# A change to a kernel

A Trainium2 kernel in raw Bass. Each change is traced through the code before it is run; then its result is given, and at the end why.

## The inputs

From the reference program:

~~~python
kernel_name = 'mk_xattn_ffn_d1_seqx_r2_6bf6b0'
~~~

The reference program's inputs, by name, type and shape:

~~~text
x: float32 [32, 512, 512]
ctx_1024: float32 [32, 512, 512]
L0_ffn_W_exp: float32 [512, 2048]
L0_ffn_b_exp: float32 [2048]
L0_ffn_up_weights: float32 [11, 1024, 2, 2]
L0_ffn_up_bias: float32 [2048]
L0_ffn_down_weights: float32 [11, 1024, 2, 2]
L0_ffn_W_con: float32 [2048, 512]
L0_ffn_b_con: float32 [512]
L0_ffn_down_bias: float32 [512]
~~~

## The kernel

This version passes the check below. Parts that the changes do not touch are left out, as marked.

~~~python
import concourse.bass as bass
from concourse import mybir
from contextlib import ExitStack
def xattn_ffn_program(nc, x_in, ctx_in, w_exp, b_exp, up_w, up_bias, down_w, w_con, b_con, down_bias, out):
    f32 = mybir.dt.float32
    f32r = mybir.dt.float32r
    i32 = mybir.dt.int32
    ALU = mybir.AluOpType
    ACT = mybir.ActivationFunctionType
    P = 128
    B, S, D = x_in.shape
    H = w_exp.shape[1]
    KD = D // P
    KH = H // P
    LOW = 7
    HIGH = up_w.shape[0] - LOW
    PAIRS = KH // 2
    E = P // KH
    R = P // E
    G = 4
    Q = 32
    J = 4
    T = B * S // (J * P)
    STEPS_PER_BATCH = S // (Q * J)
    DECAY = 0.9
    EPS = 1e-5
    U = T // 2
    NP = KH // 2
    NM = 7
    RING = 8
    PER = NP * NM
    NX = 16
# ... lines 33 to 44 stand in the diff
    W1_ORDER = (1, 0)
    NPRE = len(W1_ORDER)
    def token_rows(a):
        return a.rearrange("b s d -> (b s) d").rearrange("(g t j i) d -> g t i j d", g=G, t=T, j=J, i=Q)
    x_rows, ctx_rows, out_rows = token_rows(x_in), token_rows(ctx_in), token_rows(out)
# ... lines 50 to 56 stand in the diff
        def sb(name, shape, dt=f32, stack=es):
            return stack.enter_context(nc.sbuf_tensor(name, shape, dt))
        def sem(name):
            return es.enter_context(nc.semaphore(name))
        fold = ExitStack()
        wexp = sb("wexp", [P, KD, H], stack=fold)
        WT = sb("WT", [P, KH, D], stack=fold)
        wcon = sb("wcon", [P, KH, D], stack=fold)
        Z = sb("Z", [P, KH, D], stack=fold)
        HX = sb("HX", [P, 2, R, P], stack=fold)
        LX = sb("LX", [P, 2, KH, P], stack=fold)
        half = sb("half", [P, KH * P // 2], stack=fold)
        sel = sb("sel", [P, HIGH + 2, 2, P], stack=fold)
        fold.close()
        over = ExitStack()
        W1f = sb("W1f", [P, KH, KD, P], stack=over)
        w1_first = sb("w1_first", [P, 3, 2, 2 * P], f32r, stack=over)
        sb("gap_wt", [P, 20 * P], stack=over)
# ... lines 75 to 85 left out
        w2x = sb("w2x", [P, 4, 2, D], f32r, stack=sums)
        sums.close()
        folded = ExitStack()
        low_folded = sb("low_folded", [P, KH, D], stack=folded)
        folded.close()
        early = ExitStack()
        w2s = sb("w2s", [P, KH, D], f32r, stack=early)
# ... lines 93 to 96 left out
        w1r = sb("w1r", [P, RING, 2, 2 * P], f32r)
        w2r = sb("w2r", [P, 2, 2, 2, D], f32r)
        g32 = sb("g32", [P, 4, J * P])
        st = sb("st", [P, 3, J * P])
        late_top = sb("late_top", [P, D])
        xop = sb("xop", [P, NM, 2, 2, J * P], f32r)
        xs1 = sb("x1", [P, 2 * J, D])
        late_low = sb("late_low", [P, D])
        xs = [sb("x0", [P, 2 * J, D]), xs1]
        kv = sb("kv", [P, J, D])
        kvT = sb("kvT", [P, D // Q, Q])
        decay = sb("decay", [P, D])
        bias_row = sb("bias_row", [P, D])
        ident = sb("ident", [P, P])
        scr = sb("scr", [P, 8 * P])
        carry = sb("carry", [P, D // Q])
# ... lines 113 to 127 left out
        same_e = scr[:, 128:128 + E]
# ... lines 129 to 135 left out
        high_half = scr[:, 640:640 + R * KH // 2]
        high_full = scr[:, 768:768 + R * KH]
# ... lines 138 to 141 left out
        def rank_major(a):
            return a.rearrange("p (e r) -> p r e", e=E)
        def flat(a):
            return a.rearrange("p a b -> p (a b)")
        low_src = [flat(Z[:, 0:8, :]), flat(wcon[:, 8:16, :])]
        low_parts = [csrc_a[:, :], csrc_b[:, :]]
        low_rows = [a.rearrange("k (s n) -> k s n", s=2)
                    for a in (Z[0:KH, 8, 0:4 * P], flat(LX[:, 1, 0:4, :])[0:KH])]
        low_lanes = [flat(a)[0:KH, 0:6 * P].rearrange("k (n m) -> k n m", m=P)
                     for a in (Z[:, 14:16, :], wcon[:, 0:2, :])]
        top_src = [flat(Z[:, 10:12, :]), flat(WT[:, 8:10, :])]
        top_parts = [parts_up[:, :], csrc_a[:, 8 * P:16 * P]]
        top_choice = flat(HX[:, 0, 0:8, :]).rearrange("p (o b m) -> p o b m", o=4, b=2)
        part_choice = flat(HX[:, 0, 8:12, :]).rearrange("p (s b m) -> p s b m", s=2, b=2)
        high_src = [flat(HX[:, 1, 0:8, :]), flat(HX[:, 1, 8:16, :])]
        ps = [es.enter_context(nc.psum_tensor(f"ps{i}", [P, 512], f32)) for i in range(8)]
        ps_a, ps_b, ps_c, ps_yb = ps[0:4]
# ... lines 159 to 166 stand in the diff
        bias_loaded = sem("bias_loaded")
        wexp_loaded = [sem(f"wexp_loaded{c}") for c in range(4)]
        wcon_loaded = [sem("wcon_low_loaded"), sem("wcon_high_loaded")]
        x_loaded = [sem("xa_loaded"), sem("xb_loaded")]
        ctx_loaded = [sem("ctxa_loaded"), sem("ctxb_loaded")]
        out_stored = sem("out_stored")
        last_stored = sem("last_stored")
        ident_zero = sem("ident_zero")
        ident_ready = sem("ident_ready")
        sel_zero = sem("sel_zero")
        sel_ready = sem("sel_ready")
        const_ready = sem("const_ready")
        const_base = sem("const_base")
        neg_ready = sem("neg_ready")
        mask_ready = sem("mask_ready")
        sel_rounded = sem("sel_rounded")
        parts_zeroed = [sem("parts_up_zeroed"), sem("parts_dn_zeroed")]
# ... lines 184 to 195 left out
        fold_made = sem("fold_made")
# ... lines 197 to 217 left out
        w1_stored = [[sem(f"w1_stored{i}_{g}") for g in range(len(GROUPS))] for i in range(2)]
# ... lines 219 to 243 left out
        xhi_ready = sem("xhi_ready")
        xlo_ready = sem("xlo_ready")
# ... lines 246 to 271 left out
        FOLD += [("high_up", r, "act") for r in range(12, R)]
        FOUR = len(FOLD)
        FOLD += [("turn_high", q, "act") for q in range(R // 4)]
        FOLD += [("high_dn", r, "act") for r in range(R)]
        FOLD += [("tokens", i, "act") for i in range(J)]
        FOLD += [("bias_low", 0, "act")]
# ... lines 278 to 286 left out
        def wait_kept(eng, kind, i):
            who, count = kept_count[fold_at(kind, i)]
            eng.wait_ge(fold_kept[who], count)
        def fold_at(kind, i):
            return [(a, b) for a, b, _ in FOLD].index((kind, i))
# ... lines 292 to 331 left out
            return top_src[dn][0:4].rearrange("q (x b) -> q b x", b=2)
        TOP_PLACE = ((4, 0, 1, 2), (0, 1, 2, 3))
        TOPS = len(TOP_PLACE[0])
        TOP_FREED = (None, PARTED[0] - 1, PARTED[0], LOWS - 1)
        def w1_columns(w, r):
            return w[:, :, :, r * E:(r + 1) * E].rearrange("p k c e -> p c k e")
        def kept(kind, i, bank):
            whole = bank[:, :]
            if kind == "WT":
                return WT[:, i, :], whole
            if kind == "low_up":
                return low_folded[:, i, :], whole
            if kind == "high_up":
                return w1_columns(W1f, i), whole.rearrange("p (c k e) -> p c k e", c=KD, e=E)
            if kind == "bcol":
                return bcol, whole[:, 0:2 * KH]
            if kind == "bias_low":
                return bias_by_block, bank[0:KH, 0:P]
            if kind == "bias_turn":
                return yb, whole[:, 0:KH]
            if kind == "turn_high":
                return HX[:, 1, 4 * i:4 * i + 4, :].rearrange("p a b -> p (a b)"), whole
            if kind == "high_dn":
                return Z[:, i, :], whole
            if kind == "turn_low":
                return LX[:, 1, 4 * i:4 * i + 4, :].rearrange("p a (r e) -> p a r e", e=E),\
                    whole.rearrange("p (a e r) -> p a r e", a=4, e=E)
            assert kind == "tokens"
            return raw[:, i // J, :, :].rearrange("p c (g j i) -> p c g j i", g=G, j=J)[:, :, :, i % J, :],\
                whole.rearrange("p (c g i) -> p c g i", c=KD, g=G)
        def w2_slot(i):
            slot = W2_USE[i][0]
            if slot in W2_W1F:
                return w2s[:, W2_W1F[slot]:W2_W1F[slot] + 2, :]
            if slot in W2_DIRECT:
                par, kk = W2_DIRECT[slot]
                return w2r[:, par, kk, :, :]
            if slot == W2_APART:
                return w2s[:, 1:NP + 2:NP, :]
            return w2x[:, W2_NEXT_X[slot], :, :]
        def w2_space_free(eng, i):
            slot, use = W2_USE[i]
            if use:
                eng.wait_ge(w2_stored[slot], use * NX)
            elif slot in W2_W1F and W2_W1F[slot] % NP >= NPRE:
                eng.wait_ge(late_stored, 2 * NX)
            elif slot in W2_W1F:
                eng.wait_ge(w1_lo, NG * (W2_W1F[slot] % NP + 1))
            elif slot == W2_APART:
                eng.wait_ge(w1_lo, NG)
            elif slot == 5:
                eng.wait_ge(w1_lo, NG * (NPRE - 1))
            elif slot == 12:
                eng.wait_ge(w1_lo, NG * NPRE)
        def wait_w2_stored(eng, k):
            slot, use = W2_USE[W2_ORDER.index(k)]
            eng.wait_ge(w2_stored[slot], (use + 1) * NX)
        def w1_stage(n, g):
            m0, m1 = GROUPS[g]
            if n % 2:
                return w1r[:, m0:m1, :, :]
# ... lines 393 to 395 left out
            return xop[:, pos, :, :, :].rearrange("p v c n -> p (v c n)").rearrange("p (m a n) -> p m a n", m=4, a=2)\
                [:, first:first + m1 - m0, :, :]
        def w1_store_of(n, g):
            return w1_stored[n % 2][g], n // 2
# ... lines 400 to 412 left out
        def late_in_slot(slot, before=PER):
            return len([n for n in range(NPRE * NM, before) if n % RING == slot])
        def ctx_rows_of(h):
            return raw[:, 1, :, :] if h else kv[:, :, :]
        def x_source(m):
            h, c = ((0, 0), (0, 2), (0, 0), (0, 0), (1, 0), (1, 2), (0, 2))[m]
            return raw[:, h, c:c + 2, :]
# ... lines 420 to 435 left out
        def load_high(eng, weights, dn):
            for b in range(HIGH):
                rows, off, n = src_place(b)
                top = KH >> (b + 1)
                src = weights[LOW + b].rearrange("(i l e n) x y -> i e l (n x y)", i=top, e=E, n=R)
                dst = high_src[dn][0:rows, off:off + n].rearrange("q (l n) -> q l n", l=1 << b)
                for i in range(top):
                    eng.dma_start(dst[i * E:(i + 1) * E], src[i]).then_inc(high_loaded[dn], NX)
# ... lines 444 to 450 left out
        def move_xT(eng, h, q, moved):
            for g in range(G):
                eng.dma_start(raw[Q * q:Q * q + Q, h, :, g * P:(g + 1) * P],
                              turned_out[Q * g:Q * g + Q, :, q, :]).then_inc(moved, NX)
        @block.sync
        def _(sp):
# ... lines 457 to 460 left out
            def load_wexp(q):
                part = slice(q * H // 4, (q + 1) * H // 4)
# ... lines 463 to 469 left out
            for k in range(KH):
                who, count = kept_count[fold_at("low_up", k)]
# ... lines 472 to 474 left out
            up_src = up_dram.rearrange("k (e r) d -> (k e) (r d)", e=E)
            sp.wait_ge(up_stored, KH * NX)
            for q in range(4):
                cols = slice(q * R * D // 4, (q + 1) * R * D // 4)
                sp.dma_start(flat(Z[:, :, :])[:, cols], up_src[:, cols]).then_inc(z_loaded[q], NX)
            load_tokens(raw[:, 1, :, :], 0, ctx_rows, 1, ctx_loaded[1])
            wcon_src = w_con.rearrange("(k e r) d -> (k e) (r d)", e=E, r=R)
            sp.wait_ge(coef_spread, spread_count(1, LOWS - 1))
            for part in range(2):
                cols = slice(part * R * D // 2, (part + 1) * R * D // 2)
                sp.dma_start(flat(wcon[:, :, :])[:, cols], wcon_src[:, cols]).then_inc(wcon_loaded[part], NX)
            def load_w1(n, slot):
                sp.dma_start(w1r[:, slot, :, :].rearrange("p a n -> p (a n)").bitcast(f32), w1_dram[n])\
                  .then_inc(w1_loaded[slot], NX)
            def load_w2(p, first=False):
                if first:
                    for k in (p - 2, p + NP - 2, p, p + NP):
# ... lines 492 to 500 stand in the diff
                    m0, m1 = GROUPS[g]
                    sp.wait_ge(w1_lo, NG * n + g + 1)
                    sp.dma_start(w1_dram[p * NM + m0:p * NM + m1].rearrange("m p n -> p m n"),
                                 w1_stage(n, g).rearrange("p m a n -> p m (a n)").bitcast(f32))\
                      .then_inc(w1_store_of(n, g)[0], NX)
            def store_w2(i):
                k = W2_ORDER[i]
                who, count = kept_count[fold_at("low_dn", i)]
                sp.wait_ge(fold_kept[who], count)
                to, src = w2_dram[k % NP, :, k // NP], w2_slot(i)
                if W2_USE[i][0] != W2_APART:
                    to, src = to.rearrange("p a d -> p (a d)"), src.rearrange("p a d -> p (a d)")
                sp.dma_start(to, src.bitcast(f32)).then_inc(w2_stored[W2_USE[i][0]], NX)
            wait_kept(sp, "high_up", R - 1)
            for half_of in range(2):
# ... lines 516 to 529 stand in the diff
            store_w1(1)
            for i in range(5):
                store_w2(i)
            def load_late(p):
                if p == NPRE:
                    sp.wait_ge(late_stored, 2 * NX)
                    sp.wait_ge(gelu_bias_ready, 1)
                else:
                    sp.wait_ge(late_lo_ready, late_number(p, 0) - 1)
                cols = slice((p - NPRE) * D, (p - NPRE + 1) * D)
                sp.dma_start(late_top[:, :], late_dram[0][:, cols]).then_inc(late_loaded, NX)
                sp.dma_start(late_low[:, :], late_dram[1][:, cols]).then_inc(late_loaded, NX)
            def store_late(p, ms):
                for m in ms:
                    n = p * NM + m
                    sp.wait_ge(late_lo_ready, late_number(p, m))
                    sp.dma_start(w1_dram[n], w1r[:, n % RING, :, :].rearrange("p a n -> p (a n)").bitcast(f32))\
                      .then_inc(late_kept[n % RING], NX)
# ... lines 548 to 570 left out
            def body(u, par, first, last):
                go = not last
                if u == 1:
                    for slot in range(RING):
                        sp.wait_ge(late_kept[slot], late_in_slot(slot) * NX)
                for p in range(NP):
# ... lines 577 to 579 left out
                    for m in range(NM):
# ... lines 581 to 586 left out
                        if first and p == 0 and m == 0:
                            for stored in (*w1_stored[0], w1_stored[1][0]):
                                sp.wait_ge(stored, NPRE // 2 * NX)
                        if first and p == 0 and m == 2:
                            sp.wait_ge(w1_stored[1][2], NPRE // 2 * NX)
                        if first and p == 0 and m in (2, 3, 4):
                            store_w2(3 + m)
                        if first and p == 0 and m == 4:
                            sp.wait_ge(fold_made, fold_at("tokens", 2 * J - 1) + 1)
                            load_tokens(kv, 0, ctx_rows, u * 2 + 2, ctx_loaded[0])
                        if first and p == 0 and m == NM - 1:
                            sp.wait_ge(w1_stored[1][1], NPRE // 2 * NX)
# ... lines 599 to 604 left out
                        if go and p == int(first) and m == (2 if first else NM - 1):
                            sp.wait_ge(xlo_ready, (u + 1) * NM)
# ... lines 607 to 609 left out
                        if go and p == 1 and m == 5:
                            if first:
                                for slot in W2_NEXT_X:
                                    sp.wait_ge(w2_stored[slot], NX)
                            load_x(u + 1, 1 - par)
                        if go and p == 4 and m < G:
                            if m == 0:
                                sp.wait_ge(xlo_ready, (u + 1) * NM)
# ... lines 618 to 633 left out
        def _(pool):
# ... lines 635 to 646 left out
            def choose_high(b):
                top = KH >> (b + 1)
                for bit in range(2):
                    v = sel[0:E * top, b, bit, :].rearrange("q (i t l e) -> q i t l e", t=2, l=1 << b, e=E)[:, :, bit]
                    nc.gpsimd.affine_select(out=v, in_=v, compare_op=ALU.not_equal, fill=1.0, base=0,
                                            pattern=[[-E, top], [0, 1 << b], [-1, E]], channel_multiplier=1)\
# ... lines 653 to 675 left out
            pool.wait_ge(fold_made, fold_at("low_up", KH - 1) + 1)
            nc.gpsimd.memset(top_parts[1].bitcast(f32), 0.0).then_inc(top_zeroed, 1)
            def high_matrix(dn):
# ... lines 679 to 682 left out
                nc.gpsimd.tensor_tensor(
                    out=HX[:, dn, :, :].rearrange("p r (k e) -> p r k e", e=E),
                    in0=high_full.rearrange("p (r k) -> p r k", r=R).unsqueeze(3).to_broadcast([P, R, KH, E]),
                    in1=same_e.unsqueeze(1).unsqueeze(1).to_broadcast([P, R, KH, E]), op=ALU.mult)\
# ... lines 687 to 706 left out
            def weight_sums(n):
# ... lines 708 to 715 left out
                nc.gpsimd.tensor_tensor(out=s2, in0=s1, in1=a11, op=ALU.subtract).then_inc(wsum_ready, 1)
                nc.gpsimd.tensor_tensor(out=s3, in0=a11, in1=a21, op=ALU.subtract).then_inc(wsum_ready, 1)
                pool.wait_ge(wsum_ready, 4 * n + 3)
                nc.gpsimd.tensor_tensor(out=s4, in0=a12, in1=s2, op=ALU.subtract).then_inc(wsum_ready, 1)
# ... lines 720 to 742 left out
            wait_kept(pool, "high_up", R - 1)
# ... lines 744 to 771 left out
            def late_sums(p):
# ... lines 773 to 779 left out
                nc.gpsimd.tensor_tensor(out=s2, in0=s1, in1=a11, op=ALU.subtract).then_inc(late_summed, 1)
                nc.gpsimd.tensor_tensor(out=s3, in0=a11, in1=a21, op=ALU.subtract).then_inc(late_summed, 1)
                pool.wait_ge(late_summed, 4 * i + 3)
                nc.gpsimd.tensor_tensor(out=s4, in0=a12, in1=s2, op=ALU.subtract).then_inc(late_summed, 1)
            def late_lo(p, ms):
                for m in ms:
                    slot = (p * NM + m) % RING
                    pool.wait_ge(late_hi_ready, late_number(p, m))
                    nc.gpsimd.tensor_tensor(out=w1r[:, slot, 1, :], in0=late_source(m),
                                            in1=w1r[:, slot, 0, :].bitcast(f32), op=ALU.subtract)\
# ... lines 790 to 836 left out
        def _(act):
# ... lines 838 to 841 left out
            def fold_step(kind, i):
                n = fold_at(kind, i)
                bank = fold_bank(n)
                if kind == "low_dn":
                    act.wait_ge(fold_made, n + 1)
                    w2_space_free(act, i)
                    act.activation(w2_slot(i)[:, 0, :], bank[:, :], ACT.Copy).then_inc(hi_split, 1)
                elif FOLD[n][2] == "act":
                    act.wait_ge(fold_made, n + 1)
                    act.activation(*kept(kind, i, bank), ACT.Copy).then_inc(fold_kept["act"], 1)
# ... lines 852 to 854 left out
            def coefs_hi(dn, stage):
                act.wait_ge(low_loaded[dn], LOW_LOADS * NX)
                act.wait_ge(parts_zeroed[dn], 1)
                act.activation(low_part(dn, stage, 0), low_whole(dn, stage), ACT.Copy).then_inc(coef_hi, 1)
            def normalise(j):
                act.wait_ge(shift_step, 3)
                act.wait_ge(x1_ready, J)
                act.activation(kv[:, j, :], xs[0][:, j, :], ACT.Identity, bias=shift[:, 0, j:j + 1],
                               scale=rstd2[:, j:j + 1]).then_inc(xn_ready, 1)
            def weights_hi(n, groups=range(NG)):
                if n == 0:
                    wait_kept(act, "high_up", R - 1)
                if n == 1:
                    act.wait_ge(top_spread, 2 * TOPS)
                for g in groups:
                    if g == 2:
                        act.wait_ge(wsum_ready, 4 * n + 4)
                    stored, count = w1_store_of(n, g)
                    wait(act, stored, count * NX)
                    act.activation(w1_stage(n, g)[:, :, 0, :], w1_group(n, g), ACT.Copy).then_inc(w1_hi, 1)
# ... lines 875 to 883 stand in the diff
                elif m == 5:
                    if first:
                        wait_kept(act, "tokens", 2 * J - 1)
                    else:
# ... lines 888 to 894 stand in the diff
                act.activation(top_part(dn, 0), top_whole(dn), ACT.Copy).then_inc(coef_hi, 1)
            act.wait_ge(ident_ready, 1)
            act.activation(scr[:, 1016:1024], ident[:, 0:8], ACT.Gelu)
            for k in range(KH):
                if k == KH // 2:
                    for stage in PARTED:
                        coefs_hi(0, stage)
                    top_hi(0)
                    act.dma_start(bias_row[:, :], b_con.partition_broadcast(P)).then_inc(bias_loaded, NX)
                    act.dma_start(bias_tmp, down_bias.partition_broadcast(P)).then_inc(bias_loaded, NX)
                    for stage in PARTED:
                        coefs_hi(1, stage)
                fold_step("WT", k)
            for k in range(KH):
                fold_step("low_up", k)
                if k == 1:
                    square(0, 0)
            top_hi(1)
# ... lines 913 to 916 left out
            for e in range(E):
                last = act.activation(HX[:, 0, :, :].rearrange("p r (k e) -> p r k e", e=E)[:, :, :, e],
                                      high_full.rearrange("p (r k) -> p r k", r=R), ACT.Copy, scale=same_e[:, e:e + 1])
            last.then_inc(high_matrix_ready, 1)
            for r in range(R):
# ... lines 922 to 924 left out
                if r == 11:
                    fold_step("bcol", 0)
                if r in (9, 11, 13, 15):
                    normalise((r - 9) // 2)
            for q in range(R // 4):
                fold_step("turn_high", q)
            weights_hi(0)
            for r in range(3):
                fold_step("high_dn", r)
            act.wait_ge(high_matrix_ready, 2)
            act.activation(rank_matrix.rearrange("p (r e) -> p r e", e=E), rank_major(ident[:, :]), ACT.Copy)\
               .then_inc(rank_matrix_ready, 1)
            weights_hi(1)
            for r in range(3, R):
                fold_step("high_dn", r)
            for group in range(2):
                act.wait_ge(w1_stored[0][group], NX)
# ... lines 942 to 949 stand in the diff
            for k in range(2):
                fold_step("low_dn", k)
            for i in range(J, 2 * J):
                fold_step("tokens", i)
            for k in range(2, 4):
                fold_step("low_dn", k)
            tokens_hi(0, 3, True)
            for k in range(4, 7):
                fold_step("low_dn", k)
            tokens_hi(0, 2, True)
            def body(u, par, first, last):
                def copy(p, i, bank, m):
                    act.wait_ge(m_done, u * PER + (p * NM + m + 1))
                    act.activation(st[:, i, :], bank[:, :], ACT.Copy).then_inc(copied, 1)
                def gelu_summed(p, q, k):
                    act.wait_ge(h_ready, u * (NP * 3) + (p * 3 + q + 1))
                    act.activation(g32[:, q, :], g32[:, q, :], ACT.Gelu, bias=gelu_bias[:, k:k + 1])\
# ... lines 967 to 973 left out
                def round_g(p, q, n):
# ... lines 975 to 977 left out
                    act.activation(ghi[:, p % 2, q, :], g32[:, q, :], ACT.Copy).then_inc(ghi_ready, 1)
                def late_hi(p, ms):
                    for m in ms:
                        n = p * NM + m
                        slot = n % RING
                        act.wait_ge(m_done, n - RING + 1)
                        wait(act, late_kept[slot], late_in_slot(slot, n) * NX)
# ... lines 985 to 987 left out
                        act.activation(w1r[:, slot, 0, :], late_source(m), ACT.Copy).then_inc(late_hi_ready, 1)
                for p in range(NP):
# ... lines 990 to 993 left out
                    if first and p == 0:
                        for k in range(7, 9):
                            fold_step("low_dn", k)
                        act.wait_ge(w1_stored[0][2], NPRE // 2 * NX)
# ... lines 998 to 1010 left out
                    if first and p == 0:
# ... lines 1012 to 1016 left out
                        act.wait_ge(w1_stored[0][0], NPRE // 2 * NX)
                        act.wait_ge(w1_stored[0][1], NPRE // 2 * NX)
                        tokens_hi(u, 6, True)
                        for slot in (W2_APART, 1, 2):
                            act.wait_ge(w2_stored[slot], NX)
                        act.wait_ge(gelu_ranked, 1)
                        act.activation(gelu_bias[:, :], ps_yb[:, 0:KH], ACT.Copy).then_inc(gelu_bias_ready, 1)
                        act.wait_ge(gelu_bias_ready, 1)
                    if first and p == 1:
                        act.wait_ge(w2_stored[3], 2 * NX)
                        for slot in (4, 6, 7):
                            act.wait_ge(w2_stored[slot], NX)
# ... lines 1029 to 1069 left out
        def _(dve):
            nc.vector.memset(HX[0:Q, 0, 0:12, :], 0.0).then_inc(sel_zero, 1)
# ... lines 1072 to 1081 left out
            nc.vector.reduce_sum(same_e, ident[:, :].rearrange("p (k e) -> p e k", e=E), axis=mybir.AxisListType.X)\
# ... lines 1083 to 1090 left out
            def path_products(dn, first, stages, places, full, spare, outer):
                prev = None
                for stage in range(stages):
                    n = outer << (stage + 1)
                    cur = (full if (stages - 1 - stage) % 2 == 0 else spare)[:, 0:n]
                    bank, col = places[stage]
                    dve.wait_ge(coef_spread, spread_count(dn, first + max(stage, PARTED[0] - 1)))
                    if prev is None:
                        last = nc.vector.tensor_copy(cur.rearrange("p (o a l) -> p o a l", o=outer, a=2),
                                                     spread_view(ps[bank][:, col:col + n], first, stage, outer))
                    else:
# ... lines 1102 to 1104 left out
                        for c in range(banks):
                            coef = spread_view(ps[bank + c][:, col:col + m], first, stage, outer // banks)
# ... lines 1107 to 1118 left out
            def coefs_lo(dn, stages=PARTED):
                for stage in stages:
                    i = stage - PARTED[0]
                    dve.wait_ge(coef_hi, dn * PARTS + i + 1)
                    nc.vector.tensor_tensor(out=low_part(dn, stage, Q), in0=low_whole(dn, stage),
                                            in1=low_part(dn, stage, 0).bitcast(f32), op=ALU.subtract)\
                        .then_inc(coef_lo, 1)
            def top_lo(dn):
                dve.wait_ge(coef_hi, dn * PARTS + PARTS)
                nc.vector.tensor_tensor(out=top_part(dn, Q), in0=top_whole(dn), in1=top_part(dn, 0).bitcast(f32),
                                        op=ALU.subtract).then_inc(coef_lo, 1)
# ... lines 1130 to 1133 left out
            def top_products(dn):
                dve.wait_ge(path_product, spreads(dn, LOWS - 1))
                for c, bank in enumerate(TOP_PLACE[dn]):
                    dve.wait_ge(top_spread, dn * TOPS + c + 1)
                    whole, paths = LX[:, dn, 4 * c:4 * c + 4, :], half[:, 2 * c * P:2 * (c + 1) * P]
                    coef = spread_view(ps[bank][:, :], 0, LOW - 1, KH // 4)
                    last = path_stage(nc.vector, flat(whole), paths, coef, LOW - 1)
                last.then_inc(low_matrix_ready, 1)
            def high_products(dn):
                if dn:
                    dve.wait_ge(high_matrix_ready, 1)
                path_products(dn, LOWS, HIGH, HIGH_PLACE, high_full, high_half, R)
            def fold_step(kind, i):
                n = fold_at(kind, i)
                bank = fold_bank(n)
                if kind == "low_dn":
                    dve.wait_ge(hi_split, i + 1)
                    nc.vector.tensor_tensor(out=w2_slot(i)[:, 1, :], in0=bank[:, :], in1=w2_slot(i)[:, 0, :].bitcast(f32),
                                            op=ALU.subtract).then_inc(fold_kept["dve"], 1)
                elif FOLD[n][2] == "dve":
                    dve.wait_ge(fold_made, n + 1)
                    nc.vector.tensor_copy(*kept(kind, i, bank)).then_inc(fold_kept["dve"], 1)
            def weights_lo(n):
                for g, (m0, m1) in enumerate(GROUPS):
                    dve.wait_ge(w1_hi, NG * n + g + 1)
                    nc.vector.tensor_tensor(out=w1_stage(n, g)[:, :, 1, :], in0=w1_group(n, g),
                                            in1=w1_stage(n, g)[:, :, 0, :].bitcast(f32), op=ALU.subtract).then_inc(w1_lo, 1)
# ... lines 1161 to 1199 left out
            def gate(t, h, x, j):
# ... lines 1201 to 1207 left out
                nc.vector.scalar_tensor_tensor(out=rows, in0=x[:, c, :], scalar=mv1[:, j, 0:1], in1=rows,
                                               op0=ALU.subtract, op1=ALU.mult).then_inc(gated, 1)
# ... lines 1210 to 1217 left out
            def normalise(u, h, x, j):
# ... lines 1219 to 1223 left out
                if u == 0:
                    xn = kv[:, j, :]
                    if j == 0:
                        dve.wait_ge(x1_ready, t * J + J)
                        dve.wait_ge(xn_ready, J)
                    if h:
                        dve.wait_ge(fold_made, fold_at("tokens", j) + 1)
                elif j:
                    dve.wait_ge(xn_turned, turned_by(t, j))
                else:
                    dve.wait_ge(gate_turned, t * J + J)
                    if h:
                        dve.wait_ge(xT_moved[0], moved_by(u))
                nc.vector.tensor_scalar(xn, x[:, J * h + j, :], mv2[:, j, 0:1], rstd2[:, j:j + 1],
                                        ALU.subtract, ALU.mult).then_inc(xn_ready, 1)
                if u == 0:
                    return
                if j == 0:
                    dve.wait_ge(x1_ready, t * J + J)
                dve.wait_ge(xn_ready, n + 1)
# ... lines 1244 to 1251 stand in the diff
                if i == 0:
                    if first:
                        wait_kept(dve, "tokens", 2 * J - 1)
                    else:
                        dve.wait_ge(xT_moved[1], moved_by(u))
                    dve.wait_ge(xlo_ready, u * NM + 1)
                if i in (1, 2, 3):
                    dve.wait_ge(xsum_ready, u * 4 + i)
                if i == 2:
                    dve.wait_ge(xlo_ready, u * NM + (XPOS[3] + 1))
                out, a, b = ((r11, r12, r11), (r12, r22, r12), (r11, r22, r11), (r21, r21, r11))[i]
                nc.vector.tensor_tensor(out=out, in0=a, in1=b, op=ALU.subtract).then_inc(xsum_ready, 1)
            for k in range(KH // 4):
                fold_step("WT", k)
            dve.wait_ge(sel_padded, 2)
            dve.wait_ge(sel_ready, 2 * len(PARTED))
            nc.vector.tensor_copy(sel_parts[0:Q], part_choice[0:Q]).then_inc(sel_rounded, 1)
# ... lines 1269 to 1338 left out
            def body(u, par, first, last):
# ... lines 1340 to 1345 left out
                def block_sum(p, n, bank, i, m):
# ... lines 1347 to 1351 left out
                    nc.vector.tensor_tensor(out=by_chunk(g32[:, q, :]), in0=by_token(bank[:, :]),
                                            in1=by_token(st[:, i, :]), op=ALU.add).then_inc(h_ready, 1)
                def low_part(p, q):
                    dve.wait_ge(ghi_ready, u * (NP * 4) + (p * 4 + q + 1))
                    nc.vector.tensor_tensor(out=glo[:, p % 2, q, :], in0=g32[:, q, :],
                                            in1=ghi[:, p % 2, q, :].bitcast(f32), op=ALU.subtract).then_inc(glo_ready, 1)
# ... lines 1358 to 1461 left out
            def low_part_end(q):
                dve.wait_ge(ghi_ready, end * (NP * 4) + ((NP - 1) * 4 + q + 1))
                nc.vector.tensor_tensor(out=glo[:, (NP - 1) % 2, q, :], in0=g32[:, q, :],
                                        in1=ghi[:, (NP - 1) % 2, q, :].bitcast(f32), op=ALU.subtract).then_inc(glo_ready, 1)
# ... lines 1466 to 1482 left out
        def _(pe):
            pe.wait_ge(ident_ready, 1)
            def spread(dn):
                def stage_spread(src, place, stage, choice, order):
                    rows, off, n = src_place(stage)
                    bank, col = place
                    v = src[0:rows, off:off + n].rearrange(order, o=KH, a=2, b=2)
                    for bit in range(2):
                        last = nc.tensor.matmul(ps[bank][:, col:col + n // 2], sel[0:rows, choice, bit, :],
                                                v[:, :, :, :, bit], start=(bit == 0), stop=(bit == 1))
                    last.then_inc(coef_spread, 1)
                def whole_spread(place, stage):
                    bank, col = place
                    n = 2 << stage
                    for i in range(n):
                        at = col + i * KH
                        last = nc.tensor.matmul(ps[bank][:, at:at + KH], low_lanes[dn][:, n - 2 + i, :], ident[0:KH, 0:KH],
                                                start=True, stop=True)
                    last.then_inc(coef_spread, 1)
                def parted_spread(place, stage):
                    rows, off, n = src_place(stage)
                    bank = place[0]
                    for c in range(n // 1024):
                        for bit in range(2):
                            at = off + bit * (n // 2) + c * 512
                            last = nc.tensor.matmul(ps[bank + c][:, :], sel_parts[:, stage - PARTED[0], bit, :],
# ... lines 1509 to 1548 left out
            def fold_step(kind, i):
                n = fold_at(kind, i)
                bank = fold_bank(n)
# ... lines 1552 to 1554 left out
                if kind == "low_up":
                    nc.tensor.matmul(bank[:, :], LX[:, 0, i, :], WT[:, i, :], start=True, stop=True)\
                        .then_inc(fold_made, 1)
                    return
                if kind == "bcol":
                    pe.wait_ge(bias_loaded, 4 * NX)
                    nc.tensor.transpose(bank[:, 0:2 * KH], bias_rows, ident[0:2 * KH, 0:2 * KH]).then_inc(fold_made, 1)
                    return
                if kind == "bias_low":
                    pe.wait_ge(bias_columns_ready, 2)
                    for k in range(KH):
                        last = nc.tensor.matmul(bank[0:KH, 0:P], bias_column[k // 8][:, k % 8, :], LX[:, 0, k, :],
                                                start=(k == 0), stop=(k == KH - 1))
                    last.then_inc(fold_made, 1)
                    return
                if kind == "bias_turn":
                    wait_kept(pe, "bias_low", 0)
                    nc.tensor.transpose(bank[:, 0:KH], bias_by_block, ident[0:KH, 0:KH]).then_inc(fold_made, 1)
# ... lines 1573 to 1579 stand in the diff
                if kind == "high_dn":
                    nc.tensor.matmul(bank[:, :], HX[:, 1, i, :], wcon[:, i, :], start=True, stop=True).then_inc(fold_made, 1)
                    return
                if kind == "tokens":
                    pe.wait_ge(xn_ready, i + 1)
                for c in range(4):
                    o = bank[:, c * P:(c + 1) * P]
                    block_c = slice(c * P, (c + 1) * P)
                    if kind == "WT":
                        last = nc.tensor.transpose(o, wexp[:, c, i * P:(i + 1) * P], ident[:, :])
                    elif kind == "high_up":
                        last = nc.tensor.matmul(o, Z[:, i, block_c], HX[:, 0, i, :], start=True, stop=True)
                    elif kind == "turn_high":
                        last = nc.tensor.transpose(o, HX[:, 1, 4 * i + c, :], ident[:, :])
                    elif kind == "turn_low":
                        last = nc.tensor.transpose(o, LX[:, 1, 4 * i + c, :], ident[:, :])
                    elif kind == "tokens":
                        last = nc.tensor.transpose(o, kv[:, i % J, block_c], ident[:, :])
                last.then_inc(fold_made, 1)
# ... lines 1599 to 1619 left out
            for r in range(R):
# ... lines 1621 to 1630 left out
            for q in range(R // 4):
                fold_step("turn_high", q)
            for r in range(R):
                if r % (R // 2) == 0:
                    pe.wait_ge(wcon_loaded[r // (R // 2)], NX)
                wait_kept(pe, "turn_high", r // 4)
                fold_step("high_dn", r)
            for i in range(J):
                fold_step("tokens", i)
            fold_step("bias_low", 0)
# ... lines 1641 to 1649 left out
            def product(u, p, m, first):
                n = p * NM + m
                slot = n % RING
                if p == 0:
                    pe.wait_ge(xlo_ready, u * NM + (XPOS[m] + 1))
                if first and p >= NPRE:
                    pe.wait_ge(late_lo_ready, late_number(p, m))
                elif first and n < NM:
                    pe.wait_ge(w1_lo, NG * (NPRE - 1) + [m0 <= m < m1 for m0, m1 in GROUPS].index(True) + 1)
                else:
                    skipped = 0 if first else late_in_slot(slot)
                    pe.wait_ge(w1_loaded[slot], (u * (PER // RING) + n // RING + (slot == RING - 1) - skipped) * NX)
                if m == 0 and not (first and p == 0):
                    pe.wait_ge(gelu_ready, u * (NP * 4) + (p * 4 - 1))
                if m == 2:
                    pe.wait_ge(copied, u * (NP * 3) + (p * 3 + 1))
                if m == 3 and not (first and p == 0):
                    pe.wait_ge(h_ready, u * (NP * 3) + p * 3)
                if m == 4:
                    pe.wait_ge(copied, u * (NP * 3) + (p * 3 + 2))
                if m == 5:
                    pe.wait_ge(copied, u * (NP * 3) + (p * 3 + 3))
                if m == 6:
                    pe.wait_ge(h_ready, u * (NP * 3) + (p * 3 + 2))
                bank = (ps_b, ps_a, ps_b, ps_c, ps_b, ps_c, ps_b)[m]
# ... lines 1675 to 1681 stand in the diff
            def down_a(u, p, part, first):
                kk, js = part // 2, (0, 1) if part % 2 == 0 else (2, 3)
                q = (0, 3)[kk]
                if first and p == 0 and part == 0:
                    wait_kept(pe, "low_dn", KH - 2)
                    wait_kept(pe, "low_dn", KH - 1)
                if part == 0:
                    wait(pe, w2_loaded[p % 2], (u * (NP // 2) + p // 2) * NX)
                    pe.wait_ge(glo_ready, u * (NP * 4) + (p * 4 + 1))
                if part == 2:
                    pe.wait_ge(glo_ready, u * (NP * 4) + (p * 4 + 4))
                if p == 0 and kk == 0 and not first:
                    pe.wait_ge(ya_out, (u - 1) * J + (js[1] + 1))
                for j in js:
                    for i, (g, w) in enumerate(terms_of):
                        last = nc.tensor.matmul(ps_ya[j][:, :], g[:, p % 2, q, j * P:(j + 1) * P], w2r[:, p % 2, kk, w, :],
                                                start=(p == 0 and kk == 0 and i == 0),
                                                stop=(p == NP - 1 and kk == 1 and i == 2), skip_group_check=True)
                last.then_inc(d_done, 1)
            def down_b(u, p, j, first):
# ... lines 1702 to 1705 left out
                for kk in range(2):
                    q = (2, 1)[kk]
                    for i, (g, w) in enumerate(terms_of):
# ... lines 1709 to 1765 left out
            for j in range(J):
# ... lines 1767 to 1772 left out
                for kk in range(2):
                    q = (2, 1)[kk]
                    for i, (g, w) in enumerate(terms_of):
# ... lines 1776 to 1780 left out
def kernel(**inputs):
# ... lines 1782 to 1787 left out
    for name in _INS:
        a = _np.ascontiguousarray(inputs[name])
        arrays[f"in_{name}_dram"] = a
        args.append(nc.dram_tensor(f"in_{name}_dram", a.shape, _mybir.dt.from_np(a.dtype), kind="ExternalInput").ap())
    shape = inputs['x'].shape
    args.append(nc.dram_tensor("out_dram", shape, _mybir.dt.float32, kind="ExternalOutput").ap())
# ... lines 1794 to 1796 left out
~~~

## The check

Each version is built for the chip and then run in the instruction-level simulator with its race detector on. The run must end, and the outputs must be finite and agree with the reference within bounds. A version can fail by a data race, a semaphore race, a deadlock, NaN or inf, wrong values, a read of memory that it has not written, or a refusal by the build. The simulator fills memory that was never written with NaN and refuses most reads of bytes that still belong to an earlier tile. The race detector takes semaphore waits and drains, with what follows from them, as order. Queue order serves between TensorE's matmuls and transposes, except in the row-tile case below; on another engine it does not order a compute instruction's write after an earlier compute instruction's read, whatever the distance. It also counts as data races, when nothing orders them, two engines on one PSUM bank and 32-partition quadrant, reads included; two matmuls from different row tiles of one tiling mode into one bank and quadrant; and two Pool instructions in which different Q7 cores both read or both write the same 16 partitions, the cores being counted from each operand's start partition. A wait on an engine's compute instruction covers its earlier compute instructions. Most reads of SBUF or PSUM bytes last written under another tensor's name are refused, padding included.

## Change 1, to the kernel above

~~~diff
--- before.py
+++ after.py
@@ -33,12 +33,14 @@
     MOVES = G * G
     XPOS = (0, 1, 3, 2, 5, 4, 6)
     XORDER = (0, 1, 3, 2, 5, 4, 6)
+    XSLOT = (5, 6, 1, 0, 3, 2, 4)
     W2_APART = 0
     W2_W1F = {1: 2, 2: 10, 3: 4, 4: 12, 6: 6, 7: 14}
     W2_DIRECT = {8: (0, 1), 9: (1, 0), 10: (1, 1), 11: (0, 0)}
     W2_NEXT_X = {13: 0, 14: 1, 5: 2, 12: 3}
     W2_SLOTS = 15
     W2_ORDER = (2, 3, 4, 5, 6, 7, 12, 13, 8, 1, 9, 0, 14, 10, 11, 15)
+    LOW_BLOCKS_FIRST = 6
     W2_USE = [(i, 0) for i in range(14)] + [(3, 1), (14, 0)]
     GROUPS = ((0, 2), (6, 7), (2, 6))
     NG = len(GROUPS)
@@ -50,7 +52,6 @@
     w1_dram = nc.dram_tensor("w1_products", (PER, P, 4 * P), f32, kind="Internal").ap()
     late_dram = nc.dram_tensor("w1_folded", (2, P, (NP - NPRE) * D), f32, kind="Internal").ap()
     up_dram = nc.dram_tensor("up_low_folded", (KH, P, D), f32, kind="Internal").ap()
-    dn_dram = nc.dram_tensor("dn_high_folded", (KH, P, D), f32, kind="Internal").ap()
     w2_dram = nc.dram_tensor("w2_split", (NP, P, 2, 2, D), f32, kind="Internal").ap()
     es = ExitStack()
     with es:
@@ -159,8 +160,8 @@
         ps_ya = ps[4:8]
         end_bank = (ps_yb, ps_a, ps_c, ps_b)
         ps_f = ps[5:8]
-        dn_stored = sem("dn_stored")
-        dn_loaded = [sem(f"dn_loaded{i}") for i in range(KH // 2)]
+        dn_low_moved = sem("dn_low_moved")
+        dn_top_moved = [sem(f"dn_top_moved{q}") for q in range(R // 4)]
         low_loaded = [sem("low_up_loaded"), sem("low_dn_loaded")]
         top_loaded = [sem("top_up_loaded"), sem("top_dn_loaded")]
         coef_loaded = sem("coef_loaded")
@@ -492,9 +493,10 @@
                         wait_w2_stored(sp, k % KH)
                 sp.dma_start(w2r[:, p % 2, :, :, :].rearrange("p k a d -> p (k a d)").bitcast(f32),
                              w2_dram[p].rearrange("p k a d -> p (k a d)")).then_inc(w2_loaded[p % 2], NX)
-            def store_dn(r):
+            def move_dn(blocks, r, moved):
                 wait_kept(sp, "high_dn", r)
-                sp.dma_start(dn_dram.rearrange("k (e r) d -> (k e) r d", e=E)[:, r, :], Z[:, r, :]).then_inc(dn_stored, NX)
+                sp.dma_start(wcon[r:P:R, blocks, :].rearrange("e k d -> k e d"),
+                             Z[blocks.start * E:blocks.stop * E, r, :]).then_inc(moved, NX)
             def store_w1(n, groups=range(NG)):
                 p = W1_ORDER[n]
                 for g in groups:
@@ -516,14 +518,15 @@
                 blocks = slice(half_of * NP + NPRE, (half_of + 1) * NP)
                 sp.dma_start(late_dram[half_of], W1f[:, blocks, :, :].rearrange("p k c n -> p (k c n)"))\
                   .then_inc(late_stored, NX)
-            for r in range(6):
-                store_dn(r)
-            store_w1(0, range(2))
-            for r in range(6, R):
-                store_dn(r)
-            sp.wait_ge(dn_stored, R * NX)
-            for i, k in enumerate(W2_ORDER):
-                sp.dma_start(wcon[:, k, :], dn_dram[k]).then_inc(dn_loaded[i // 2], NX)
+            store_w1(0, range(1))
+            sp.wait_ge(fold_made, fold_at("high_dn", R // 2 - 1) + 1)
+            for r in range(R):
+                move_dn(slice(0, KH // 2), r, dn_low_moved)
+                if r == R // 2:
+                    store_w1(0, range(1, 2))
+            sp.wait_ge(fold_made, fold_at("high_dn", R - 1) + 1)
+            for r in range(R):
+                move_dn(slice(KH // 2, KH), r, dn_top_moved[r // 4])
             store_w1(0, range(2, NG))
             sp.wait_ge(w1_stored[0][0], NX)
             load_w1(RING - 1, RING - 1)
@@ -875,9 +878,13 @@
             def tokens_hi(u, m, first):
                 if not first:
                     act.wait_ge(m_done, u * PER + (m + 1 - NM))
+                if first and XSLOT[m] < R // 4:
+                    act.wait_ge(dn_low_moved, R * NX)
+                    act.wait_ge(dn_top_moved[XSLOT[m]], 4 * NX)
+                if first and m == 6:
+                    act.wait_ge(w1_stored[0][2], NX)
                 if m in (0, 1):
                     if first:
-                        act.wait_ge(dn_stored, R * NX)
                         wait_kept(act, "tokens", J - 1)
                     else:
                         act.wait_ge(xT_moved[0], moved_by(u))
@@ -888,7 +895,7 @@
                         act.wait_ge(xT_moved[1], moved_by(u))
                 else:
                     act.wait_ge(xsum_ready, u * 4 + {3: 1, 4: 2, 2: 3, 6: 4}[m])
-                act.activation(xop[:, XPOS[m], 0, :, :], x_source(m), ACT.Copy).then_inc(xhi_ready, 1)
+                act.activation(xop[:, XSLOT[m], 0, :, :], x_source(m), ACT.Copy).then_inc(xhi_ready, 1)
             def top_hi(dn):
                 act.wait_ge(top_loaded[dn], NX)
                 act.wait_ge(top_zeroed, dn + 1)
@@ -942,8 +949,8 @@
             for i in range(J):
                 fold_step("tokens", i)
             tokens_hi(0, 0, True)
+            fold_step("bias_low", 0)
             tokens_hi(0, 1, True)
-            fold_step("bias_low", 0)
             for q in range(KH // 4):
                 fold_step("turn_low", q)
             fold_step("bias_turn", 0)
@@ -1244,8 +1251,8 @@
                 nc.vector.transpose(turned[:, :, j, :], xn).then_inc(xn_turned, 1)
             def tokens_lo(u, m):
                 dve.wait_ge(xhi_ready, u * NM + (XPOS[m] + 1))
-                nc.vector.tensor_tensor(out=xop[:, XPOS[m], 1, :, :], in0=x_source(m),
-                                        in1=xop[:, XPOS[m], 0, :, :].bitcast(f32), op=ALU.subtract).then_inc(xlo_ready, 1)
+                nc.vector.tensor_tensor(out=xop[:, XSLOT[m], 1, :, :], in0=x_source(m),
+                                        in1=xop[:, XSLOT[m], 0, :, :].bitcast(f32), op=ALU.subtract).then_inc(xlo_ready, 1)
             def token_sum(u, i, first=False):
                 r11, r12 = raw[:, 0, 0:2, :], raw[:, 1, 0:2, :]
                 r21, r22 = raw[:, 0, 2:4, :], raw[:, 1, 2:4, :]
@@ -1573,7 +1580,11 @@
                     return
                 if kind == "low_dn":
                     k = W2_ORDER[i]
-                    pe.wait_ge(dn_loaded[i // 2], 2 * NX)
+                    if i == 0:
+                        pe.wait_ge(dn_low_moved, R * NX)
+                    if i == LOW_BLOCKS_FIRST:
+                        for moved in dn_top_moved:
+                            pe.wait_ge(moved, 4 * NX)
                     nc.tensor.matmul(bank[:, :], LX[:, 1, k, :], wcon[:, k, :], start=True, stop=True)\
                         .then_inc(fold_made, 1)
                     return
@@ -1675,7 +1686,7 @@
                 opens = m in (0, 1, 3)
                 terms = [(w, v, c) for c in range(2) for w, v in ((0, 0), (0, 1), (1, 0))]
                 for i, (w, v, c) in enumerate(terms):
-                    last = nc.tensor.matmul(bank[:, :], w1r[:, slot, w, c * P:(c + 1) * P], xop[:, XPOS[m], v, c, :],
+                    last = nc.tensor.matmul(bank[:, :], w1r[:, slot, w, c * P:(c + 1) * P], xop[:, XSLOT[m], v, c, :],
                                             start=(opens and i == 0), stop=(i == len(terms) - 1), skip_group_check=True)
                 last.then_inc(m_done, 1)
             terms_of = ((ghi, 0), (ghi, 1), (glo, 0))
~~~

### Trace

1. The hunks, in order.
- Constants: adds `XSLOT = (5, 6, 1, 0, 3, 2, 4)` and `LOW_BLOCKS_FIRST = 6`.
- DRAM: drops `dn_dram`.
- Semaphores: `dn_stored` and `dn_loaded[8]` give way to `dn_low_moved` and `dn_top_moved[4]`.
- sync helper: `store_dn` (Z to DRAM) becomes `move_dn` (Z to wcon, SBUF to SBUF).
- sync order: 16 stores plus 16 loads become 16 low-block moves and 16 top-block moves, with the `store_w1(0, ...)` groups placed among them.
- scalar `tokens_hi`: new waits, and output at `xop[:, XSLOT[m], 0]`.
- scalar order: `bias_low` now precedes `tokens_hi(0, 1, True)`.
- vector `tokens_lo` uses `XSLOT`.
- tensor `low_dn` waits on the new semaphores.
- tensor `product` reads `xop[:, XSLOT[m]]`.

2. Sizes. `W2_ORDER` names blocks 0 to 15, so KH = 16, `E = P // KH` = 8 and `R = P // E` = 16. The four `c * P` slices of a 512-column bank give D = 512. Z and wcon are both [128, 16, 512].

3. Semaphore totals. `dn_low_moved` gets 16 moves of 16, which is 256, and both waits ask for `R * NX` = 256. `dn_top_moved[r // 4]` gets four moves, 64, and the waits ask for `4 * NX` = 64. Several DMAs in flight share one semaphore, which the Trainium skill's DMA page warns about for intermediate counts. Every wait takes the full total, so no partial count is relied on. The number of semaphores falls by four.

4. May a move overwrite wcon while TensorE still reads it? `high_dn` r reads `wcon[:, i, :]` with i = r. Low moves write blocks 0 to 7, after `sp.wait_ge(fold_made, fold_at("high_dn", R // 2 - 1) + 1)`, so readers 0 to 7 are done. Top moves write blocks 8 to 15 after the same wait for `R - 1`. The two sets are disjoint from any reader left running. Each move also holds `wait_kept(sp, "high_dn", r)` before it reads `Z[:, r, :]`. Ordering closes.

5. Is `low_dn` fed in time? For i = 0 to 5, k = 2, 3, 4, 5, 6, 7, all below 8, covered by `dn_low_moved` at i = 0. At i = 6, k = 12, and all four top semaphores are awaited first. Blocks 1 and 0 come later and are covered too. This closes.

6. Does the wait chain hang? ScalarE awaits `w1_stored[0][0]` and `[0][1]` after it has kept all `high_dn` steps it owns. Group 0 is stored before the moves. Group 1 is stored at low r = 8, needing only `high_dn` 0 to 8 kept and `w1_lo`. Group 2 follows the top moves, which need only `high_dn`. None of these needs a token step, so no cycle shows in the printed lines.

7. Are the xop slots free? One slot is 2·2·512·4 = 8 KiB, and four Z rows are 8 KiB. The code pairs slot s below 4 with `dn_top_moved[s]`, rows 4s to 4s+3, and also waits for all low moves. That fits a layout where xop begins where Z does; the deciding allocation lines are left out. HX (16 KiB) would then be slots 4 and 5, and `LX[:, 0]` slot 6. Slot 5 is written after `wait_kept(act, "tokens", J - 1)`, which follows every `high_dn`. Slot 6 is written after the `bias_low` step, whose `fold_made` wait covers the last read of `LX[:, 0]`. Slot 4 has the new wait on `w1_stored[0][2]`. The printed waits agree with that reading.

8. Do counts still match? The `xhi_ready` and `xlo_ready` waits keep `XPOS`, the position in issue order, while addresses use `XSLOT`. `XSLOT` is a permutation of 0 to 6, and writer, splitter and `product` all use it. This closes.

9. Does the move carry the right element to the right place? The removed pair gives the mapping. The store was `dn_dram.rearrange("k (e r) d -> (k e) r d", e=E)[:, r, :]` from `Z[:, r, :]`, so `dn_dram[k, 16e + r] = Z[8k + e, r]`. The load was `wcon[:, k, :]` from `dn_dram[k]`. The required result is `wcon[16e + r, k, :] = Z[8k + e, r, :]`.

10. The new destination is `wcon[r:P:R, blocks, :].rearrange("e k d -> e k d")`. The rearrange changes nothing: dims are e (8, partition step 16), k (8), d (512). The source `Z[blocks.start * E:blocks.stop * E, r, :]` is 64 consecutive partitions by 512, and its row index is 8k' + e, k outermost. Both sides hold 64·512 elements. Walked in order, destination row number n is (e = n // 8, k' = n % 8), while source row n is (k' = n // 8, e = n % 8).

11. By hand for the low half, r = 0:
- n = 0: `wcon[0, 0]` gets Z[0], required Z[0]; right.
- n = 1: `wcon[0, 1]` gets Z[1]; required k = 1, e = 0, Z[8]; wrong.
- n = 8: `wcon[16, 0]` gets Z[8]; required Z[1]; wrong.
- n = 27: `wcon[48, 3]` gets Z[27]; required Z[27]; right.
- n = 63: `wcon[112, 7]` gets Z[63]; right.
So 8 of 64 rows land right and 56 are swapped between block and lane. For the top half, n = 1 writes `wcon[0, 9]` from Z[65] where Z[72] is required. The same holds for every r.

12. Could the row order of Z have changed so that e is outermost? Z is written by `high_dn` from `HX[:, 1, i, :]`, built with `"p r (k e) -> p r k e"`, and `wcon_src` is `"(k e r) d -> (k e) (r d)"`. No hunk touches either, nor `LX[:, 1, k, :]`, which contracts with `wcon[:, k, :]`. The suspicion stands: `low_dn` multiplies each block's matrix by rows belonging to other blocks.

13. Would the build stop the move on its shape, [8, 8, 512] against [64, 512]? The element counts match, both sides take partitions from dim 0 only as the DMA page requires, and the innermost run is 2 KiB. The Trainium skill does not say that the dims must match one by one, so a refusal stays possible but unsupported.

14. Is any wcon byte left stale? Partitions r, r+16, ..., r+112 over r = 0 to 15 cover all 128, and both halves cover all 16 blocks. The data is finite and written, merely permuted. It then reaches `w2_slot`, `w2_dram` and every down product, hence all outputs.

15. Weighing. Orders, counts and slots close where printed. The permutation of the folded down weights is certain on every schedule and spoils 7/8 of the rows before `low_dn`. The forecast is finite but wrong outputs, with a shape refusal by the build as the lesser alternative.

Verdict before the run: it gives wrong values (chance of passing: 6 in 100).

### Result

The version was refused by the build.

~~~text
AssertionError: Cannot rearrange SBTensorHandle or PSumTensorHandle across different partitions
  line 1805, in kernel: xattn_ffn_program(nc, *args)
  line 456, in xattn_ffn_program: @block.sync
  line 524, in _: move_dn(slice(0, KH // 2), r, dn_low_moved)
  line 498, in move_dn: sp.dma_start(wcon[r:P:R, blocks, :].rearrange("e k d -> k e d"),
~~~

## Trying a fix

The message refuses `wcon[r:P:R, blocks, :].rearrange("e k d -> k e d")`, line 498, reached from the first low move, line 524. `wcon` is an SBUF tensor and e is its partition dim: eight partitions, 16 apart. The pattern puts the block dim k in front and makes e a later dim, and change 1 added that line. Steps 9 to 11 misquote the pattern as one that changes nothing; the permutation found there is not this fault. Merely dropping the rearrange would cause it, since the 64 source partitions run k first. A repair must keep partitions in dim 0 on both sides: one move per block, `wcon[r:P:R, k, :]` from the eight partitions `Z[k * E:(k + 1) * E, r, :]`. Eight moves then replace each one, so all four waits on the totals need the factor NP.

~~~diff
--- before.py
+++ after.py
@@ -496,6 +496,6 @@
             def move_dn(blocks, r, moved):
                 wait_kept(sp, "high_dn", r)
-                sp.dma_start(wcon[r:P:R, blocks, :].rearrange("e k d -> k e d"),
-                             Z[blocks.start * E:blocks.stop * E, r, :]).then_inc(moved, NX)
+                for k in range(blocks.start, blocks.stop):
+                    sp.dma_start(wcon[r:P:R, k, :], Z[k * E:(k + 1) * E, r, :]).then_inc(moved, NX)
             def store_w1(n, groups=range(NG)):
                 p = W1_ORDER[n]
@@ -880,6 +880,6 @@
                     act.wait_ge(m_done, u * PER + (m + 1 - NM))
                 if first and XSLOT[m] < R // 4:
-                    act.wait_ge(dn_low_moved, R * NX)
-                    act.wait_ge(dn_top_moved[XSLOT[m]], 4 * NX)
+                    act.wait_ge(dn_low_moved, R * NP * NX)
+                    act.wait_ge(dn_top_moved[XSLOT[m]], 4 * NP * NX)
                 if first and m == 6:
                     act.wait_ge(w1_stored[0][2], NX)
@@ -1582,8 +1582,8 @@
                     k = W2_ORDER[i]
                     if i == 0:
-                        pe.wait_ge(dn_low_moved, R * NX)
+                        pe.wait_ge(dn_low_moved, R * NP * NX)
                     if i == LOW_BLOCKS_FIRST:
                         for moved in dn_top_moved:
-                            pe.wait_ge(moved, 4 * NX)
+                            pe.wait_ge(moved, 4 * NP * NX)
                     nc.tensor.matmul(bank[:, :], LX[:, 1, k, :], wcon[:, k, :], start=True, stop=True)\
                         .then_inc(fold_made, 1)
~~~

Both sides of each move are now [8, 512] with partitions in dim 0, and `wcon[16e + r, k]` gets `Z[8k + e, r]` as the removed pair through DRAM gave it. The totals are 16·8·16 = 2048 for the low moves and 4·8·16 = 512 for each top semaphore, matching the waits. The risks are a limit on semaphore values or queued moves, and a race over the new `xop` slots, whose layout is left out. Passing is the likelier outcome. Chance of passing: 70 in 100.

The patched version passed the check.

The run confirms that the 256 one-block moves build, land the right rows and meet their raised totals in the simulator; the patched version was not run on a chip. The patch cures the fault, and gives up moving eight blocks with one DMA. The four raised waits were not tested apart from the split. One correction: "Steps 9 to 11 misquote the pattern" is too wide. Step 10 misquotes it; step 9 has the mapping right, and step 11 counts from the misquote.

## Why change 1 failed

The deciding rule is the build's own: a `rearrange` of an `SBTensorHandle` or `PSumTensorHandle`, as the message names them, may not move the partition dim out of first place. The Trainium skill's SBUF and DMA pages give the matching hardware rule, that partitions come from dim 0 alone. Before the change the reordering stood on the DRAM side: `store_dn` rearranged `dn_dram`, while `Z[:, r, :]` and `wcon[:, k, :]` kept their partitions first.

On a chip. The build refuses this version, so no program exists and nothing reaches a chip.

The trace in hindsight. Step 10 went wrong by saying of the destination that "The rearrange changes nothing". Copied correctly, the printed line shows a free dim placed ahead of the partition dim.

Step 11's count of 8 rows right in 64 belongs to the misquoted pattern. In the printed one every row n has matching k and e, so the mapping is the one that step 9 requires, and only the form is refused. Step 12's suspicion and step 14's "merely permuted" fall with it.

Step 13 asked about a refusal but only over shape, and claimed that both sides take partitions from dim 0, which the destination does not. Step 15 therefore called a fault certain that this version does not have, and ranked the refusal as the lesser alternative. The patched version keeps step 9's mapping and passes.

To carry over. When a change puts a `rearrange` on an SBUF or PSUM tensor, as here where a direct SBUF-to-SBUF move replaces a DRAM round trip, copy the string exactly and check that the partition dim is still dim 0. Only then compare the row order of the two sides.
